# A change to a kernel

A Trainium2 kernel in raw Bass. Each change is traced through the code before it is run; then its result is given, and at the end why.

## The inputs

From the reference program:

~~~python
kernel_name = 'mk_seq_preln_d1_jaxref_r4_5a07e1'
~~~

The reference program's inputs, by name, type and shape:

~~~text
L0_attn_x: float32 [8, 1024, 256]
L0_attn_W_q: float32 [256, 256]
L0_attn_W_k: float32 [256, 256]
L0_attn_W_v: float32 [256, 256]
L0_attn_W_o: float32 [256, 256]
L0_attn_log_c: float32 []
L0_attn_beta: float32 []
L0_attn_attention_bias: float32 []
L0_ffn_kernel: bfloat16 [256, 256]
L0_ffn_input_scale: float32 [1]
L0_ffn_kernel_scale: float32 [1]
L0_ffn_bias: bfloat16 [256]
~~~

## The kernel

This version passes the check below. Parts that the changes do not touch are left out, as marked.

~~~python
import math
from contextlib import ExitStack
import concourse.bass as bass
from concourse import mybir
ALU = mybir.AluOpType
ACT = mybir.ActivationFunctionType
AX = mybir.AxisListType
F32 = mybir.dt.float32
BF16 = mybir.dt.bfloat16
I32 = mybir.dt.int32
P = 128
ACT_SET = "natural_log_exp_and_others"
EPS = 1e-5
# ... lines 14 to 17 left out
B, S, D = 8, 1024, 256
H, DH = 16, 16
HG, HPG = 4, 4
GT = 4
GTOK = GT * P
NG = B * S // GTOK
KT = S // P
RD = 18
RU = 19
HB = 32
NS = 16
VW = DH + NS
PW = 2 * DH + NS
STEPS = HG * KT
N = NG * STEPS
UNIT = 4
RING = 4
FLT_MAX = 3.4028234e38
BOTH = 2
EARLY = 4
PROJECT_SLOTS = 35
FINISH_SLOTS = 34
PROJECT_USES = {("X", 0): (4, BOTH), ("X", 1): (5, BOTH),
                ("M", 0): (7, BOTH), ("M", 1): (8, BOTH), ("M", 2): (9, BOTH), ("M", 3): (10, BOTH),
                ("M", 4): (11, BOTH), ("M", 5): (12, BOTH), ("M", 6): (13, BOTH), ("M", 7): (15, BOTH),
# ... lines 43 to 50 stand in the diff
              ("R", 3): (20, BOTH)}
SECOND_USES = dict(PROJECT_USES)
SECOND_USES.update({("R", i): (24 + i, 0 if i in (3, 6) else BOTH) for i in range(8)})
SECOND_USES.update({("A", 0): (27, 1), ("A", 1): (30, 1)})
FIRST_FILLS = ([("X", 0, 0, 6), ("X", 0, 1, 7)] + [("M", 0, i, (2, 3, 4, 5, 6, 7, 2, 3)[i]) for i in range(8)]
               + [("X", 1, 0, 4), ("X", 1, 1, 5)] + [("M", 1, i, (6, 7, 2, 3, 4, 5, 6, 7)[i]) for i in range(8)]
               + [("R", 0, 4, 4), ("R", 0, 0, 5)]
               + [("R", 0, i, bank) for i, bank in ((5, 6), (1, 7), (6, 6), (2, 7), (7, 6), (3, 7))])
FIRST_PLACE = {(kind, n, i): j for j, (kind, n, i, bank) in enumerate(FIRST_FILLS)}
class Shared:
    pass
class Steps:
    def __init__(self, eng, sem, start):
        self.eng, self.sem, self.start, self.n = eng, sem, start, 0
    def __call__(self, ins):
        ins.then_inc(self.sem, 1)
        self.n += 1
        self.eng.wait_ge(self.sem, self.start + self.n)
    def mark(self, ins):
        ins.then_inc(self.sem, 1)
        self.n += 1
    def settle(self):
        self.eng.wait_ge(self.sem, self.start + self.n)
# ... lines 74 to 80 left out
def _sb(nc, ctx, name, shape, dt=F32):
    return ctx.enter_context(nc.sbuf_tensor(name, shape, dt))
def _sem(nc, ctx, name):
    return ctx.enter_context(nc.semaphore(name))
def setup_stage(nc, ctx, g, scratch, kraw, kval, ktmp, ktmp2):
# ... lines 86 to 90 left out
    w_in, s_in, k_in = (_sem(nc, ctx, n) for n in ("w_in", "s_in", "k_in"))
    consts, wt_ps, sc_ps, wt_done = (_sem(nc, ctx, n) for n in ("consts", "wt_ps", "sc_ps", "wt_done"))
    v_steps, to_act, to_dve, g_steps, const_rdy = (
        _sem(nc, ctx, n) for n in ("v_steps", "to_act", "to_dve", "g_steps", "const_rdy"))
    own = {}
    def sync(sp):
        for k, w in enumerate((g.W_q, g.W_k, g.W_v, g.W_o)):
            sp.dma_start(wraw[:, k], w.rearrange("(c p) d -> p c d", p=P)).then_inc(w_in, 16)
        for k, a in enumerate((g.log_c, g.beta, g.attention_bias, g.input_scale, g.kernel_scale)):
            sp.dma_start(srow[0:1, k:k + 1], a.rearrange("(a n) -> a n", a=1)).then_inc(s_in, 16)
        sp.dma_start(brow, g.ffn_bias.rearrange("(a n) -> a n", a=1)).then_inc(s_in, 16)
# ... lines 102 to 104 left out
        step = Steps(pool, g_steps, 0)
# ... lines 106 to 117 left out
    def tensor(pe):
        pe.wait_ge(consts, 4)
        pe.wait_ge(w_in, 16 * 4)
        for k in range(4):
            for oc in range(2):
                for dc in range(2):
                    ins = pe.transpose(g.ps[:, 2 + k, dc * D + oc * P:dc * D + oc * P + P],
# ... lines 125 to 147 left out
    def vector(v):
        step = Steps(v, v_steps, 0)
        v.wait_ge(sc_ps, 2)
        step(v.tensor_copy(t[:, 0:5], g.ps[:, 0, 0:5]))
        step.mark(v.tensor_copy(g.bias_b[:, :], g.ps[:, 1, 0:D]))
        step(v.tensor_scalar(t[:, 20:22], t[:, 0:2], -1.0, None, ALU.mult))
        v.tensor_tensor(t[:, 6:8], t[:, 0:2], t[:, 20:22], ALU.min).then_inc(to_act, 1)
        step(v.tensor_scalar(t[:, 22:24], t[:, 0:2], 0.0, None, ALU.max))
        v.wait_ge(to_dve, 2)
        v.tensor_tensor(g.sc[:, 0:2], t[:, 22:24], t[:, 10:12], ALU.add).then_inc(to_act, 1)
        v.wait_ge(to_act, 2)
        v.wait_ge(to_dve, 4)
        step(v.reciprocal(t[:, 24:25], t[:, 13:14]))
        step(v.tensor_scalar(t[:, 25:26], t[:, 24:25], g.C_SP, t[:, 13:14], ALU.mult, ALU.add))
        step(v.tensor_scalar(g.SQC, t[:, 25:26], 0.5, None, ALU.mult))
        step(v.reciprocal(g.ISQC, g.SQC))
        step(v.tensor_scalar(g.NEGB, g.C_BP, g.ISQC, -1.0, ALU.mult, ALU.mult))
        step(v.tensor_scalar(g.M2SC, g.SQC, -2.0, None, ALU.mult))
        step(v.tensor_scalar(t[:, 19:20], t[:, 2:3], -1.0, None, ALU.mult))
        step(v.tensor_tensor(t[:, 18:19], t[:, 19:20], t[:, 19:20], ALU.subtract))
        step(v.tensor_scalar(t[:, 14:15], g.ISQC, -EPS, None, ALU.add))
        v.tensor_scalar(t[:, 15:16], t[:, 14:15], g.SQC, None, ALU.mult).then_inc(to_act, 1)
        v.wait_ge(to_dve, 7)
        step(v.tensor_tensor(t[:, 26:27], t[:, 16:17], t[:, 17:18], ALU.subtract))
        step(v.tensor_scalar(g.ZS, t[:, 26:27], g.ISQC, 0.5, ALU.mult, ALU.mult))
        step(v.reciprocal(g.INV_SIN, t[:, 3:4]))
        step(v.reciprocal(g.INV_SK, t[:, 4:5]))
        step(v.tensor_scalar(g.S_OUT, t[:, 3:4], t[:, 4:5], None, ALU.mult))
        v.sem_inc(const_rdy, 1)
        own["v"] = step.n
    def vector_kernel(v):
        step = Steps(v, v_steps, own["v"])
# ... lines 180 to 196 left out
def root_guess(v, step, x, y):
    step(v.tensor_scalar(y.bitcast(I32), x.bitcast(I32), -0.5, SEED, ALU.mult, ALU.add))
def newton(v, step, x, y, t, times):
    for _ in range(times):
        step(v.tensor_tensor(t, y, y, ALU.mult))
        step(v.scalar_tensor_tensor(t, t, -0.5, x, ALU.mult, ALU.mult))
        step(v.scalar_tensor_tensor(y, t, 1.5, y, ALU.add, ALU.mult))
# ... lines 204 to 206 left out
    def add(self, key):
        self.place[key] = len(self.place)
# ... lines 209 to 212 left out
def at(table, slot, half):
    return [key for key, where in table.items() if where == (slot, half) or (half, where) == (1, (slot, BOTH))]
def begun(table, slot):
    return [key for key, where in table.items() if where == (slot, BOTH)]
def halves(part, items):
    items = list(items)
    return items if part is None else items[:len(items) // 2] if part == 0 else items[len(items) // 2:]
def project_stage(nc, ctx, g, a, uses):
    def sb(name, shape, dt=F32):
        return _sb(nc, ctx, name, shape, dt)
    xt = sb("xt", [P, GT, D])
    stats, mv = sb("stats", [P, GT, 6]), sb("mv", [P, GT, 2])
    veps, rstd, rtmp = (sb(n, [P, GT]) for n in ("veps", "rstd", "rtmp"))
# ... lines 226 to 228 left out
    ss, y, y2 = (sb(n, [P, GT, 3 * H]) for n in ("ss", "y", "y2"))
# ... lines 230 to 239 left out
    (x1_in, p_filled, p_copied, a_filled, squared, reduced, p_steps, zeroed) = (
        _sem(nc, ctx, "pr_" + n) for n in (
            "x1_in", "p_filled", "p_copied", "a_filled", "squared", "reduced", "p_steps", "zeroed"))
# ... lines 243 to 249 left out
    OWN = {0: 9, 1: 10, 9: 2, 11: 2, 13: 2, 16: 3, 17: 4, 18: 6, 19: 2, 20: 6, 21: 5, 22: 4}
    PER = sum(OWN.values())
    def pool_zero(pool, setup):
        step = Steps(pool, zeroed, 0)
# ... lines 254 to 264 left out
    def sync(sp, n, k):
        if k == 6 and n + 1 < NG:
            sp.wait_ge(a.b7_filled, uses.after(("X", n, 1)))
            sp.dma_start(xt[:, :, :], g.x_g[n + 1]).then_inc(x_in, 16)
        if k == 34:
            b, u = n // 2, n % 2
            toks = slice(u * GTOK, (u + 1) * GTOK)
            kts = slice(u * GT, (u + 1) * GT)
            if n == 0:
                sp.wait_ge(p_copied, len(FIRST_FILLS))
            else:
                sp.wait_ge(a.b7_copied, uses.after(("R", n, 3 if n == 1 else 7)))
            sp.dma_start(g.q_d[b, :, :, toks], a.q_T[:, n % 3]).then_inc(a.stored, 16)
            sp.dma_start(g.k_d[b, :, :, toks], a.k_T[:, b % 2, :, toks]).then_inc(a.stored, 16)
            sp.wait_ge(v_rdy, 2 * n + 2)
            sp.dma_start(g.v_d[b, :, kts, :], a.vals[:, b % 2, kts].rearrange("p k c r -> p k (c r)")).then_inc(
                a.stored, 16)
            sp.wait_ge(rows_rdy, 2 * n + 2)
            sp.dma_start(g.rk_d[b, :, :, kts], a.rk[:, b % 2, :, kts]).then_inc(a.stored, 16)
    def first_sync(sp, which):
# ... lines 285 to 288 left out
        else:
            sp.wait_ge(p_filled, FIRST_PLACE["X", 0, 1] + 1)
            sp.dma_start(xt[:, :, :], g.x_g[2]).then_inc(x_in, 16)
    def fill(pe, n, key, bank, part=None):
        kind, i = key
        if kind == "X":
            for t in halves(part, range(GT)):
                ins = pe.transpose(bank[:, t * P:(t + 1) * P], x_of(n)[:, t, i * P:(i + 1) * P], g.ident[:, :])
        elif kind == "M":
            t, half = i // 2, i % 2
            for dc in halves(part, range(2)):
                ins = pe.matmul(bank[:, 0:384], xnT[:, dc, t * P:(t + 1) * P],
                                g.wT[:, dc, half * 384:(half + 1) * 384], start=dc == 0, stop=dc == 1)
        elif kind == "R":
            qk, hg = i // HG, i % HG
            for t in halves(part, range(GT)):
                ins = pe.transpose(bank[:, t * P:(t + 1) * P],
                                   rows[:, qk, t, hg * HPG:(hg + 1) * HPG, :].rearrange("p h r -> p (h r)"),
                                   g.ident[:, :])
        elif i == 0:
            pe.wait_ge(amax_rdy, n + 1)
            ins = pe.transpose(bank[0:2 * H, 0:P], amax[:, :], g.ident[:, :])
        else:
            pe.wait_ge(amax_r_rdy, n + 1)
            ins = pe.transpose(bank[0:1, 0:2 * H], amax_r[:, :], g.ident[0:2 * H, 0:2 * H])
        return ins
    def tensor(pe, n, key, part=None):
        kind, i = key
        if part != 1:
            if uses.before((kind, n, i)):
                pe.wait_ge(a.b7_copied, uses.before((kind, n, i)))
            else:
                pe.wait_ge(p_copied, len(FIRST_FILLS))
            if kind == "X" and i == 0:
                pe.wait_ge(xn_rdy, n + 1)
            if kind == "R" and i % HG == 0:
                pe.wait_ge(rows_rdy, 2 * n + 2 - i // HG)
        ins = fill(pe, n, key, g.ps[:, 7, :], part)
        if part != 0:
            ins.then_inc(a.b7_filled, 1)
    def first_tensor(pe, j):
        kind, n, i, bank = FIRST_FILLS[j]
        emptied = [k + 1 for k in range(j) if FIRST_FILLS[k][3] == bank]
        if kind == "M":
            emptied.append(FIRST_PLACE["X", n, 1] + 1)
        if emptied:
            pe.wait_ge(p_copied, max(emptied))
        if kind == "X":
            pe.wait_ge(xn_rdy, n + 1)
        if kind == "R":
# ... lines 339 to 345 stand in the diff
    def first_scalar(act, j):
        kind, n, i, bank = FIRST_FILLS[j]
        src = g.ps[:, bank, :]
        act.wait_ge(p_filled, j + 1)
        if kind == "X":
            act.activation(xnT[:, i, :], src, ACT.Copy).then_inc(p_copied, 1)
        elif kind == "M":
            t, half = i // 2, i % 2
            act.activation(qkv_of(n)[:, t, 24 * half:24 * (half + 1), :].rearrange("p h d -> p (h d)"),
                           src[:, 0:384], ACT.Copy).then_inc(p_copied, 1)
            if half == 1:
                act.wait_ge(p_copied, j + 1)
# ... lines 358 to 360 left out
        else:
            qk, hg = i // HG, i % HG
            dst = a.k_T[:, 0, hg, 0:GTOK] if qk else a.q_T[:, 0, hg, :]
            act.activation(dst, src, ACT.Copy).then_inc(p_copied, 1)
    def copy(v, n, key):
        kind, i = key
        b, u = n // 2, n % 2
        if n:
# ... lines 369 to 375 stand in the diff
        elif kind == "M":
            t, half = i // 2, i % 2
            v.tensor_copy(qkv[:, t, 24 * half:24 * (half + 1), :].rearrange("p h d -> p (h d)"),
                          bank[:, 0:384]).then_inc(a.b7_copied, 1)
        elif kind == "R":
            qk, hg = i // HG, i % HG
            if i == 0 and n >= 3:
                v.wait_ge(a.pv_done, STEPS * (n - 2))
                v.wait_ge(a.stored, 64 * n)
            if qk == 0:
                v.tensor_copy(a.q_T[:, n % 3, hg, :], bank).then_inc(a.b7_copied, 1)
            else:
                v.tensor_copy(a.k_T[:, b % 2, hg, u * GTOK:(u + 1) * GTOK], bank).then_inc(a.b7_copied, 1)
        elif i == 0:
            v.tensor_reduce(amax_r[:, :], bank[0:2 * H, 0:P], AX.X, ALU.max).then_inc(amax_r_rdy, 1)
# ... lines 391 to 412 left out
    def scalar(act, n, k):
        if k == 20:
            act.wait_ge(n_rdy, n + 1)
            act.activation(e[:, :, :], nrm[:, :, :], ACT.Exp, scale=g.M2SC).then_inc(e_rdy, 1)
    def first_vector(v, n, step):
        for t in range(GT):
            v.wait_ge(squared, GT * n + t + 1)
            v.tensor_reduce(ss[:, t, :], squares(t).rearrange("p (h d) -> p h d", d=DH), AX.X, ALU.add).then_inc(
# ... lines 421 to 434 left out
    def vector(v, n, k, first=None):
        b, u = n // 2, n % 2
        step = first or Steps(v, d_steps, PER * (n - 2) + sum(count for slot, count in OWN.items() if slot < k))
        xt, qkv = x_of(n), qkv_of(n)
# ... lines 439 to 454 left out
        if k == 2:
            for t in range(GT):
                ins = v.tensor_scalar(xt[:, t, :], xt[:, t, :], mv[:, t, 0:1], rstd[:, t:t + 1],
# ... lines 458 to 498 left out
        if k == 22:
            if n >= 4:
                v.wait_ge(a.stored, 64 * n)
# ... lines 502 to 505 left out
            v.tensor_reduce(amax[:, :], a4[:, :, :].rearrange("p t h -> p h t"), AX.X, ALU.max).then_inc(amax_rdy, 1)
# ... lines 507 to 513 left out
    p.pool_zero, p.sync, p.tensor, p.copy, p.scalar, p.vector = pool_zero, sync, tensor, copy, scalar, vector
    p.first_sync, p.first_tensor, p.first_largest, p.await_largest = first_sync, first_tensor, first_largest, await_largest
    p.first_scalar, p.first_vector, p.p_steps = first_scalar, first_vector, p_steps
    p.v_rdy, p.p_copied = v_rdy, p_copied
    return p
def finish_stage(nc, ctx, g, prefix, on, b7_filled, b7_copied, uses):
    def sb(name, shape, dt=F32):
        return _sb(nc, ctx, prefix + name, shape, dt)
    xt = sb("xt", [P, GT, D])
    sq = sb("osq", [P, GT, H, DH])
    ss, y, y2 = (sb("o" + n, [P, GT, H]) for n in ("ss", "y", "y2"))
    ocT = sb("ocT", [P, 2, GTOK])
    x1 = sb("x1", [P, GT, D])
    stats, mv = sb("stats", [P, GT, 6]), sb("mv", [P, GT, 2])
    veps, rstd, rtmp, rmax = (sb(n, [P, GT]) for n in ("veps", "rstd", "rtmp", "rmax"))
    xb, xq = sb("xb", [P, GT, D], BF16), sb("xq", [P, GT, D], BF16)
    scaled = sq
    xqT, yb = xb[:, :, :].rearrange("p t d -> p (t d)").rearrange("p (c n) -> p c n", c=2), xq
    vf, sp1, sp2 = xt[:, :, :].rearrange("p t d -> p (t d)"), sq[:, :, :, :].rearrange("p t h d -> p (t h d)"), \
        ocT[:, :, :].rearrange("p c n -> p (c n)")
    (f_in, oc_rdy, xq_rdy, yb_rdy, res_rdy, res_out, steps_v) = (_sem(nc, ctx, prefix + n) for n in (
        "in", "oc", "xq", "yb", "res", "out", "steps_v"))
    psb = g.ps[:, 7, :].bitcast(BF16)
    OWN = {3: 1, 4: 2, 6: 11, 20: 9, 21: 10, 22: 4, 23: 2, 24: 2, 27: 2, 32: 1}
    PER = sum(OWN.values())
# ... lines 539 to 545 stand in the diff
            sp.dma_start(g.out_g[n], x1[:, :, :]).then_inc(res_out, 16)
    def tensor(pe, n, key, part=None):
        kind, i = key
        bank = g.ps[:, 7, :]
        if part != 1:
            if uses.before((kind, n, i)):
                pe.wait_ge(b7_copied, uses.before((kind, n, i)))
            if kind == "T" and i == 0:
                pe.wait_ge(oc_rdy, n + 1)
            if kind == "Q":
                pe.wait_ge(xq_rdy, n + 1)
        if kind == "T":
            for t in halves(part, range(GT)):
                ins = pe.transpose(bank[:, t * P:(t + 1) * P],
                                   scaled[:, t, i * 8:(i + 1) * 8, :].rearrange("p h d -> p (h d)"), g.ident[:, :])
        elif kind == "W":
            for a in halves(part, range(2)):
                t = 2 * i + a
                for dc in range(2):
                    ins = pe.matmul(bank[:, a * D:(a + 1) * D], ocT[:, dc, t * P:(t + 1) * P],
                                    g.woT[:, dc, :], start=dc == 0, stop=dc == 1)
        elif kind == "Q":
            for dc in halves(part, range(2)):
                for t in range(GT):
                    ins = pe.transpose(psb[:, dc * GTOK + t * P:dc * GTOK + (t + 1) * P],
                                       xq[:, t, dc * P:(dc + 1) * P], g.ident_b[:, :])
        else:
            for a in halves(part, range(2)):
                t = 2 * i + a
                for dc in range(2):
                    ins = pe.matmul(bank[:, a * D:(a + 1) * D], xqT[:, dc, t * P:(t + 1) * P],
                                    g.kq[:, dc, :], start=dc == 0, stop=dc == 1)
        if part != 0:
            ins.then_inc(b7_filled, 1)
    def copy(v, n, key):
        kind, i = key
        bank = g.ps[:, 7, :]
        v.wait_ge(b7_filled, uses.after((kind, n, i)))
        two = slice(2 * i, 2 * i + 2)
        if kind == "T":
            v.tensor_copy(ocT[:, i, :], bank).then_inc(b7_copied, 1)
        elif kind == "W":
            if i == 0:
                v.wait_ge(f_in, 16 * (n + 1))
                if n >= 1:
                    v.wait_ge(res_out, 16 * n)
            v.tensor_tensor(x1[:, two, :].rearrange("p t d -> p (t d)"),
                            xt[:, two, :].rearrange("p t d -> p (t d)"), bank, ALU.add).then_inc(b7_copied, 1)
        elif kind == "Q":
            v.tensor_copy(xqT[:, :, :], psb.rearrange("p (c n) -> p c n", c=2)).then_inc(b7_copied, 1)
        else:
            v.tensor_scalar(yb[:, two, :].rearrange("p t d -> p (t d)"), bank, g.S_OUT, None,
                            ALU.mult).then_inc(b7_copied, 1)
    def vector(v, n, k, on_rdy=None):
        step = Steps(v, steps_v, PER * n + sum(count for slot, count in OWN.items() if slot < k))
# ... lines 601 to 616 left out
        if k == 20:
            v.wait_ge(b7_copied, uses.after(("W", n, 1)))
# ... lines 619 to 639 left out
        if k == 25:
            v.tensor_tensor(xq[:, :, :].rearrange("p t d -> p (t d)"), sp2, sp1, ALU.subtract).then_inc(xq_rdy, 1)
        if k == 27:
            step(v.tensor_reduce(rmax[:, :], xt[:, :, :], AX.X, ALU.max, apply_absolute_value=True))
            step(v.tensor_scalar(rmax[:, :], rmax[:, :], FLT_MAX / 464.001, 0.0, ALU.mult, ALU.mult))
        if k == 32:
            v.wait_ge(b7_copied, uses.after(("Y", n, 1)))
            step(v.tensor_tensor(yb[:, :, :], yb[:, :, :], g.bias_b[:, :].unsqueeze(1).broadcast_to([P, GT, D]),
                                 ALU.add))
            for t in range(GT):
                ins = v.scalar_tensor_tensor(x1[:, t, :], yb[:, t, :], rmax[:, t:t + 1], x1[:, t, :],
# ... lines 651 to 658 stand in the diff
    with ExitStack() as ctx:
        def sb(name, shape, dt=F32):
            return _sb(nc, ctx, name, shape, dt)
        a = Shared()
        a.q_T = sb("q_T", [P, 3, HG, GTOK])
        a.k_T = sb("k_T", [P, 2, HG, S])
        a.vals = sb("vals", [P, 2, KT, H // 2, PW])
# ... lines 666 to 668 left out
        U = sb("U", [P, RING, HPG, GTOK])
        OTs = sb("OTs", [P, GTOK])
        den = sb("den", [P, GT * HPG])
        on = sb("on", [P, GT, H, DH])
        cm = sb("cm", [P, NG * HG])
        past, red, ones_c = sb("past", [P, 1]), sb("red", [P, 2]), sb("ones_c", [P, 1])
        names = ("d_rdy", "freed", "exp_done", "pv_done", "ot_done", "on_done", "open_rdy", "b7_filled",
                 "b7_copied", "stored", "m_rdy", "past_rdy", "sum_steps", "max_steps",
                 "flag_ps", "ln_open", "rqb_in")
        (d_rdy, freed, exp_done, a.pv_done, ot_done, on_done, a.open_rdy, a.b7_filled, a.b7_copied,
         a.stored, m_rdy, past_rdy, sum_steps, max_steps, flag_ps, ln_open, rqb_in) = (
# ... lines 680 to 692 stand in the diff
            return found
        def projected(G, s):
            slots = [(2, k) for k in ([], [], [0, 1], [2, 3])[s]] if G == 0 and s < 4 else [(2, STEPS * G + s)]
            slots += [(n, STEPS * (G + 2 - n) + s + EARLY) for n in range(3, NG)]
            return [(n, k) for n, k in slots if 0 <= k < PROJECT_SLOTS]
# ... lines 698 to 704 stand in the diff
            first_use[n] = len(uses.place)
# ... lines 706 to 718 stand in the diff
        flat = finish.sq[:, :, :, :].rearrange("p t h d -> p (t h d)")
        setup = setup_stage(nc, ctx, g, U[:, 0:2].rearrange("p r h q -> p (r h q)"), finish.xb[:, 0:2, :],
                            flat[:, 0:2 * D], flat[:, 2 * D:], finish.ocT[:, 0, :])
        KERNEL_STEP = 12
        def split(n):
            return n // STEPS, (n % STEPS) // KT, n % KT
        def banks(n):
# ... lines 726 to 736 left out
        with nc.Block() as block:
            @block.sync
            def _(sp):
                def load_rq(x):
                    G, hg = x // HG, x % HG
                    b, u = G // 2, G % 2
                    if hg == 0:
                        sp.wait_ge(a.stored, 64 * (G + 1))
# ... lines 745 to 748 left out
                    sp.dma_start(rqb[:, :, :], rq.unsqueeze(0).broadcast_to([P, HPG, GTOK])).then_inc(rqb_in, 16)
# ... lines 750 to 752 left out
                setup.sync_kernel(sp)
                project.first_sync(sp, 2)
                project.sync(sp, 0, 34)
                load_rq(0)
                for n in range(N):
                    G, s = n // STEPS, n % STEPS
                    if n % KT == UNIT and n + KT < N:
# ... lines 760 to 773 stand in the diff
                project.pool_zero(pool, setup)
            @block.tensor
            def _(pe):
                def turned(n, i):
                    if n == 0:
                        pe.wait_ge(project.p_copied, FIRST_PLACE["R", n, i] + 1)
                    else:
                        pe.wait_ge(a.b7_copied, uses.after(("R", n, i)))
                def distances(n, second):
# ... lines 783 to 789 left out
                    if second and n >= 1:
                        pe.wait_ge(freed, n)
                    if not second and n >= 2:
                        pe.wait_ge(freed, n - 1)
                    for i in range(2):
                        h = 2 * second + i
                        ins = pe.matmul(g.ps[:, 2 * pair + i, :], a.k_T[HB * h:HB * h + RD, b % 2, hg, kt * P:(kt + 1) * P],
                                        a.q_T[HB * h:HB * h + RD, G % 3, hg, :], start=True, stop=True)
                    if second:
                        ins.then_inc(d_rdy, 1)
                def values(n):
                    G, hg, kt = split(n)
                    b = G // 2
                    pe.wait_ge(exp_done, n + 1)
                    pe.wait_ge(project.v_rdy, 2 * (2 * b + kt // 4 + 1))
                    if n == 0:
                        pe.wait_ge(project.p_copied, FIRST_PLACE["R", 0, 7] + 1)
                    if kt == 0 and n >= KT:
                        pe.wait_ge(ot_done, n // KT)
                    for h in range(HPG):
                        ins = pe.matmul(g.ps[HB * h:HB * h + VW, 6, :], a.vals[:, b % 2, kt, (hg * HPG + h) // 2, DH * (h % 2):DH * (h % 2) + VW],
                                        U[:, n % RING, place(n, h), :], start=kt == 0, stop=kt == KT - 1)
                    ins.then_inc(pv_done, 1)
                def turn_sums(G, hg):
                    x = HG * G + hg
                    pe.wait_ge(a.b7_copied, uses.before(("S", G, hg)))
                    pe.wait_ge(ot_done, x + 1)
                    for t in range(GT):
                        ins = pe.transpose(g.ps[:, 7, t * P:(t + 1) * P], OTs[:, t * P:(t + 1) * P], g.ident[:, :])
                    ins.then_inc(a.b7_filled, 1)
                def use(kind, n, i, part=None):
                    if kind == "S":
                        turn_sums(n, i)
                    elif (kind, i) in FINISH_USES:
                        finish.tensor(pe, n, (kind, i), part)
                    else:
                        project.tensor(pe, n, (kind, i), part)
                def keep_busy(used):
                    pe.wait_ge(a.b7_copied, used)
                    pe.matmul(g.ps[:, 7, 0:D], g.ident[:, :], g.woT[:, 0, :], start=True, stop=True)
                setup.tensor(pe)
                for j, (kind, n, i, bank) in enumerate(FIRST_FILLS):
                    if (kind, n, i) == ("M", 0, 0):
                        setup.await_weights(pe)
                    if (kind, n, i) == ("R", 0, 4):
                        project.first_largest(pe, 0)
# ... lines 836 to 845 stand in the diff
                        distances(n + 1, 1)
# ... lines 847 to 853 stand in the diff
                        use(*key)
                    if n == 2:
                        distances(n + 2, 0)
                    for key in both:
                        use(*key, 0)
                    unused = n > 2 and not in_step(G, s, 0) + in_step(G, s, 1)
                    if unused:
                        keep_busy(first_use[n])
                    if n >= 1:
                        values(n - 1)
                    for key in in_step(G, s, 1):
                        use(*key, 1 if key in both else None)
# ... lines 866 to 873 stand in the diff
            @block.scalar
            def _(act):
                act.preload_act_table_set(ACT_SET)
                exponent = act.alloc_register("exponent")
                def first_copies(kinds, n, numbers):
                    for j, (kind, m, i, bank) in enumerate(FIRST_FILLS):
                        if kind in kinds and m == n and i in numbers:
# ... lines 881 to 883 left out
                def log(n, is_open):
                    if is_open:
                        act.wait_ge(freed, n + 1)
                        act.activation(U[:, n % RING], U[:, n % RING], ACT.Ln, scale=-2.0, bias=1.0).then_inc(ln_open, 1)
                    else:
# ... lines 889 to 891 left out
                        act.activation(U[:, n % RING].rearrange("p b n -> p (b n)"), chunk(n), ACT.Ln,
                                       scale=-2.0 / EPS, bias=1.0).then_inc(freed, 1)
                def power(n, *logs):
                    for done in logs:
                        act.wait_ge(done, n + 1)
                    act.activation(U[:, n % RING], U[:, n % RING], ACT.Exp, scale=exponent).then_inc(exp_done, 1)
                def unit(n0, is_open):
# ... lines 899 to 902 left out
                        project.scalar(act, 1, 20)
                    for n in range(n0, n0 + UNIT):
                        G, s = n // STEPS, n % STEPS
                        if is_open and n > n0:
                            power(n - 1, ln_open)
                        log(n, is_open)
                        if not is_open and n > n0:
# ... lines 910 to 916 stand in the diff
                                power(n0 - 1, freed, ln_open)
                            act.sem_inc(ln_open, UNIT)
                        for m, k in projected(G, s):
                            project.scalar(act, m, k)
                setup.scalar_weights(act)
                first_copies("X", 0, range(2))
# ... lines 923 to 929 left out
                act.activation(past[:, :], g.NEGB, ACT.Exp, scale=math.log(2.0 * U_EXACT + 1.0)).then_inc(past_rdy, 1)
                act.reg_load(exponent, g.NEGB[0:1, :].bitcast(I32))
                first_copies("R", 0, (4, 0))
                for n0 in range(0, N, UNIT):
                    o = opened(n0)
                    act.wait_ge(a.open_rdy, flags_of(n0))
                    hold(act, passed_act)
                    is_open = act.value_load(a.opens[0:1, o:o + 1], min_val=0, max_val=1)
                    with act.If(is_open > 0):
                        unit(n0, True)
# ... lines 940 to 945 stand in the diff
                first.mark(v.memset(ones_c[:, :], 1.0))
                def bound(n):
                    G, hg, kt = split(n)
                    if n >= RING:
                        v.wait_ge(pv_done, n - RING + 1)
                    for h in range(HPG):
                        ins = v.tensor_scalar(U[:, n % RING, place(n, h), :], rqb[:, h, :],
                                              a.rk[:, (G // 2) % 2, hg * HPG + h, kt:kt + 1],
                                              1.0 / EPS, ALU.mult, ALU.min)
                    ins.then_inc(m_rdy, 1)
                def clamp(n):
# ... lines 957 to 959 left out
                    v.tensor_tensor(all4, all4, chunk(n), ALU.mult).then_inc(freed, 1)
                def copy_sums(x):
                    v.wait_ge(pv_done, KT * (x + 1))
                    if x >= 1:
                        v.wait_ge(a.b7_filled, uses.after(("S", (x - 1) // HG, (x - 1) % HG)))
                    v.tensor_copy(OTs[:, :], g.ps[:, 6, :]).then_inc(ot_done, 1)
                def normalise(G, hg):
# ... lines 967 to 970 left out
                    v.wait_ge(a.b7_filled, uses.after(("S", G, hg)))
# ... lines 972 to 974 left out
                    for odd in range(2):
                        v.tensor_tensor(on[:, :, hg * HPG + odd:(hg + 1) * HPG:2, :],
                                        pairs[:, :, odd * (2 * VW - DH):odd * (2 * VW - DH) + DH].rearrange(
                                            "p (t c) r -> p t c r", t=GT),
                                        den[:, odd::2].rearrange("p (t c) -> p t c", t=GT).unsqueeze(3).broadcast_to(
                                            [P, GT, HPG // 2, DH]), ALU.mult).then_inc(on_done, 1)
                    v.wait_ge(on_done, 2 * x + 2)
                    v.sem_inc(a.b7_copied, 1)
                def copy(kind, n, i):
                    if kind == "S":
                        normalise(n, i)
                    elif (kind, i) in FINISH_USES:
                        finish.copy(v, n, (kind, i))
                    else:
                        project.copy(v, n, (kind, i))
                def unit(n0, is_open):
                    for n in range(n0, n0 + UNIT):
# ... lines 992 to 996 left out
                            copy(*key)
                        for key in in_step(G, s, 1):
                            copy(*key)
                        if n % KT == 0 and n >= KT:
                            copy_sums(n // KT - 1)
                        for m, k in finished(G, s):
# ... lines 1003 to 1008 stand in the diff
                    project.vector(v, 0, k, first)
                setup.vector(v)
                for k in range(3):
                    project.vector(v, 1, k, first)
                project.first_vector(v, 0, first)
                for i in range(2):
                    project.copy(v, 0, ("A", i))
                project.first_vector(v, 1, first)
                for n0 in range(0, N, UNIT):
# ... lines 1018 to 1020 left out
                    is_open = v.value_load(a.opens[0:1, o:o + 1], min_val=0, max_val=1)
                    with v.If(is_open > 0):
                        v.wait_ge(rqb_in, 16 * (n0 // KT + 1))
                        bound(n0)
                        clamp(n0)
                        unit(n0, True)
                    with v.Else():
                        v.sem_inc(m_rdy, UNIT)
# ... lines 1029 to 1039 stand in the diff
                v.wait_ge(max_steps, 2)
                v.tensor_scalar(red[:, 0:1], red[:, 0:1], past[:, :], None, ALU.is_gt).then_inc(max_steps, 1)
                v.wait_ge(max_steps, 3)
                v.tensor_tensor(red[:, 0:1], red[:, 0:1], red[:, 1:2], ALU.add).then_inc(max_steps, 1)
                v.wait_ge(flag_ps, 1)
                v.tensor_copy(g.flag[:, :], g.ps[0:1, 7, 0:1]).then_inc(max_steps, 1)
def emit_general(nc, g):
    with ExitStack() as ctx:
# ... lines 1048 to 1053 left out
        X, Z, T = sb("X", [P, S]), sb("Z", [P, S]), sb("T", [P, S])
        WT = sb("WT", [P, KT, P])
        Og, rsum = sb("Og", [P, DH]), sb("rsum", [P, 1])
        gin, p_rdy, v_rdy, a_rdy, gout = (_sem(nc, ctx, "ge_" + n) for n in ("in", "p_rdy", "v_rdy", "a_rdy", "out"))
        passed_sp = _sem(nc, ctx, "ge_passed_sp")
        gv, ga, ga_ones = (_sem(nc, ctx, "ge_" + n) for n in ("v_steps", "a_steps", "ones"))
        GIN = 16 * 4
        def steps(eng, body, stored=None):
            needed = eng.value_load(g.flag[0:1, 0:1], min_val=0, max_val=2 * P)
            with eng.If(needed > 0):
# ... lines 1064 to 1069 left out
                if stored is not None:
                    eng.wait_ge(stored, 16 * (B * H * KT + 1))
        with nc.Block() as block:
            @block.sync
            def _(sp):
# ... lines 1075 to 1092 left out
            def _(pe):
                def body(b, hg, c, odd, t, n):
# ... lines 1095 to 1104 left out
                    for k in range(KT):
                        ins = pe.transpose(g.ps[:, 5 + k // 4, (k % 4) * P:(k % 4 + 1) * P], Z[:, k * P:(k + 1) * P],
# ... lines 1107 to 1109 left out
                    for k in range(KT):
                        ins = pe.matmul(g.ps[:, 7, 0:DH + 1], WT[:, k, :], Vs[:, k, :], start=k == 0, stop=k == KT - 1)
# ... lines 1112 to 1114 left out
            def _(act):
# ... lines 1116 to 1167 left out
        on = _sb(nc, ctx, "rf_on", [P, GT, H, DH])
        uses = Uses()
# ... lines 1170 to 1174 left out
        finish = finish_stage(nc, ctx, g, "rf_", on, b7_filled, b7_copied, uses)
# ... lines 1176 to 1210 left out
def layer_kernel(nc, x, W_q, W_k, W_v, W_o, log_c, beta, attention_bias, ffn_w, input_scale, kernel_scale,
# ... lines 1212 to 1217 left out
    g.out_g = out.rearrange("b (u t p) d -> (b u) p t d", t=GT, p=P)
# ... lines 1219 to 1223 left out
    with ExitStack() as root:
        def sb(name, shape, dt=F32):
            return root.enter_context(nc.sbuf_tensor(name, shape, dt))
        g.ident = sb("ident", [P, P])
        g.ident_b = sb("ident_b", [P, P], BF16)
        g.sel = sb("sel", [P, P])
        g.wT = sb("wT", [P, 2, 3 * D])
        g.woT = sb("woT", [P, 2, D])
        g.kq = sb("kq", [P, 2, D], BF16)
        g.bias_b = sb("bias_b", [P, D], BF16)
        g.flag = sb("flag", [1, 1], I32)
        g.ps = root.enter_context(nc.psum_tensor("ps", [P, 8, 512], F32))
        g.sc = sb("sc", [P, 16])
        (g.C_SP, g.C_BP, g.SQC, g.ISQC, g.NEGB, g.ZS, g.M2SC, g.EAB, g.INV_SIN, g.INV_SK, g.S_OUT) = (
            g.sc[:, k:k + 1] for k in range(11))
# ... lines 1239 to 1260 left out
~~~

## The check

Each version is built for the chip and then run in the instruction-level simulator with its race detector on. The run must end, and the outputs must be finite and agree with the reference within bounds. A version can fail by a data race, a semaphore race, a deadlock, NaN or inf, wrong values, a read of memory that it has not written, or a refusal by the build. The simulator fills memory that was never written with NaN and refuses most reads of bytes that still belong to an earlier tile.

## Change 1, to the kernel above

~~~diff
--- before.py
+++ after.py
@@ -43,8 +43,11 @@
                 ("R", 0): (25, BOTH), ("R", 1): (26, BOTH), ("R", 2): (27, 0), ("A", 0): (27, 1),
                 ("R", 3): (28, BOTH), ("R", 4): (29, BOTH), ("R", 5): (31, 0), ("A", 1): (31, 1),
                 ("R", 6): (32, BOTH), ("R", 7): (33, BOTH)}
+TOLD = 12
 FINISH_USES = {("T", 0): (12, BOTH), ("T", 1): (13, BOTH), ("W", 0): (14, BOTH), ("W", 1): (15, BOTH),
                ("Q", 0): (30, BOTH), ("Y", 0): (31, 0), ("Y", 1): (31, 1)}
+SHORT_USES = dict(FINISH_USES)
+SHORT_USES.update({("Q", 0): (27, BOTH), ("Y", 0): (28, 0), ("Y", 1): (28, 1)})
 SUM_STEPS = 10
 FIRST_USES = {("R", 4): (2, 0), ("A", 0): (2, 0), ("A", 1): (2, 1), ("R", 5): (3, BOTH), ("R", 6): (6, BOTH),
               ("R", 7): (14, BOTH), ("R", 0): (16, BOTH), ("R", 1): (17, BOTH), ("R", 2): (19, BOTH),
@@ -339,7 +342,9 @@
             pe.wait_ge(rows_rdy, 2 * n + 2 - i // HG)
         fill(pe, n, (kind, i), g.ps[:, bank, :]).then_inc(p_filled, 1)
     def first_largest(pe, i):
-        fill(pe, 0, ("A", i), g.ps[:, i, :]).then_inc(a_filled, 1)
+        if i == 0:
+            pe.wait_ge(p_copied, FIRST_PLACE["M", 1, 7] + 1)
+        fill(pe, 0, ("A", i), g.ps[:, 6 + i, :]).then_inc(a_filled, 1)
     def await_largest(pe):
         pe.wait_ge(amax_r_rdy, 1)
         pe.wait_ge(o_steps, 1)
@@ -369,7 +374,7 @@
             bank = g.ps[:, 7, :]
             v.wait_ge(a.b7_filled, uses.after((kind, n, i)))
         else:
-            bank = g.ps[:, i, :]
+            bank = g.ps[:, 6 + i, :]
             v.wait_ge(a_filled, i + 1)
         if kind == "X":
             v.tensor_copy(xnT[:, i, :], bank).then_inc(a.b7_copied, 1)
@@ -539,7 +544,7 @@
     def sync(sp, n, k):
         if k == 2:
             if n >= 1:
-                sp.wait_ge(res_rdy, n)
+                sp.wait_ge(steps_v, PER * (n - 1) + sum(count for slot, count in OWN.items() if slot <= 27))
             sp.dma_start(xt[:, :, :], g.x_g[n]).then_inc(f_in, 16)
         if k == 33:
             sp.wait_ge(res_rdy, n + 1)
@@ -651,8 +656,126 @@
                                              ALU.add, ALU.add)
             ins.then_inc(res_rdy, 1)
         assert step.n == OWN.get(k, 0), (k, step.n)
+    (l_steps, l_scaled, l_filled, l_act, l_vec) = (
+        _sem(nc, ctx, prefix + "last_" + n) for n in ("steps", "scaled", "filled", "act", "vec"))
+    LAST_OWN = {27: 1, 28: 2, 29: 7, 30: 4}
+    LAST = NG - 1
+    def last_early(v, k):
+        step = Steps(v, l_steps, sum(count for slot, count in LAST_OWN.items() if slot < k))
+        last_heads(v, step, slice(0, TOLD), [k])
+        assert step.n == LAST_OWN.get(k, 0), (k, step.n)
+    def last_heads(v, step, hs, pieces):
+        count = hs.stop - hs.start
+        if 27 in pieces:
+            step(v.tensor_tensor(sq[:, :, hs, :], on[:, :, hs, :], on[:, :, hs, :], ALU.mult))
+        if 28 in pieces:
+            step(v.tensor_reduce(ss[:, :, hs], sq[:, :, hs, :], AX.X, ALU.add))
+            step(v.tensor_scalar(ss[:, :, hs], ss[:, :, hs], EPS * EPS, None, ALU.max))
+        if 29 in pieces:
+            root_guess(v, step, ss[:, :, hs], y[:, :, hs])
+            newton(v, step, ss[:, :, hs], y[:, :, hs], y2[:, :, hs], 2)
+        if 30 in pieces:
+            newton(v, step, ss[:, :, hs], y[:, :, hs], y2[:, :, hs], 1)
+            step(v.tensor_scalar(y[:, :, hs], y[:, :, hs], g.ZS, 1.0, ALU.mult, ALU.min))
+        if 31 in pieces:
+            v.tensor_tensor(scaled[:, :, hs, :], on[:, :, hs, :],
+                            y[:, :, hs].unsqueeze(3).broadcast_to([P, GT, count, DH]), ALU.mult).then_inc(l_scaled, 1)
+    def last_sync(sp):
+        for half in range(2):
+            two = slice(2 * half, 2 * half + 2)
+            sp.wait_ge(res_rdy, LAST + half + 1)
+            sp.dma_start(g.out_g[LAST][:, two, :], x1[:, two, :]).then_inc(res_out, 16)
+        sp.wait_ge(res_out, 16 * (NG + 1))
+    def last_tensor(pe, keep_busy):
+        def turn(i, bank):
+            for t in range(GT):
+                ins = pe.transpose(g.ps[:, bank, t * P:(t + 1) * P],
+                                   scaled[:, t, i * 8:(i + 1) * 8, :].rearrange("p h d -> p (h d)"), g.ident[:, :])
+            ins.then_inc(l_filled, 1)
+        pe.wait_ge(l_scaled, 1)
+        turn(0, 0)
+        keep_busy(5, 8)
+        pe.wait_ge(l_scaled, 2)
+        turn(1, 1)
+        pe.wait_ge(l_vec, 1)
+        for t in range(GT):
+            pe.wait_ge(l_act, 1 + t // 2)
+            for dc in range(2):
+                ins = pe.matmul(g.ps[:, 2 + t, 0:D], ocT[:, dc, t * P:(t + 1) * P], g.woT[:, dc, :],
+                                start=dc == 0, stop=dc == 1)
+            ins.then_inc(l_filled, 1)
+        pe.wait_ge(l_act, 2)
+        keep_busy(1, 24)
+        pe.wait_ge(xq_rdy, NG)
+        turned = g.ps[:, 6, :].bitcast(BF16)
+        for dc in range(2):
+            for t in range(GT):
+                ins = pe.transpose(turned[:, dc * GTOK + t * P:dc * GTOK + (t + 1) * P],
+                                   xq[:, t, dc * P:(dc + 1) * P], g.ident_b[:, :])
+        ins.then_inc(l_filled, 1)
+        pe.wait_ge(l_vec, 2)
+        pe.wait_ge(l_act, 3)
+        for t in range(GT):
+            for dc in range(2):
+                ins = pe.matmul(g.ps[:, t // 2, (t % 2) * D:(t % 2 + 1) * D], xqT[:, dc, t * P:(t + 1) * P],
+                                g.kq[:, dc, :], start=dc == 0, stop=dc == 1)
+            if t % 2 == 1:
+                ins.then_inc(l_filled, 1)
+    def last_scalar(act):
+        act.wait_ge(l_filled, 1)
+        act.activation(ocT[:, 0, :], g.ps[:, 0, :], ACT.Copy).then_inc(l_act, 1)
+        act.wait_ge(l_filled, 2)
+        act.activation(ocT[:, 1, 2 * P:], g.ps[:, 1, 2 * P:], ACT.Copy).then_inc(l_act, 1)
+        act.wait_ge(l_filled, 7)
+        act.activation(xqT[:, 1, :], g.ps[:, 6, :].bitcast(BF16)[:, GTOK:], ACT.Copy).then_inc(l_act, 1)
+        for half in range(2):
+            act.wait_ge(l_filled, 8 + half)
+            act.activation(yb[:, 2 * half:2 * half + 2, :].rearrange("p t d -> p (t d)"), g.ps[:, half, :], ACT.Copy,
+                           scale=g.S_OUT).then_inc(l_act, 1)
+    def last_vector(v):
+        step = Steps(v, l_steps, sum(LAST_OWN.values()))
+        last_heads(v, step, slice(TOLD, H), range(27, 32))
+        v.wait_ge(l_filled, 2)
+        v.tensor_copy(ocT[:, 1, 0:2 * P], g.ps[:, 1, 0:2 * P]).then_inc(l_vec, 1)
+        v.wait_ge(f_in, 16 * NG)
+        v.wait_ge(res_out, 16 * LAST)
+        for t in range(GT):
+            v.wait_ge(l_filled, 3 + t)
+            step(v.tensor_tensor(x1[:, t, :], xt[:, t, :], g.ps[:, 2 + t, 0:D], ALU.add))
+            step.mark(v.bn_stats(stats[:, t, :], x1[:, t, :]))
+        step.settle()
+        for t in range(GT):
+            step.mark(v.bn_aggr(mv[:, t, :], stats[:, t, :]))
+        step.settle()
+        step(v.tensor_scalar(veps[:, :], mv[:, :, 1], EPS, None, ALU.add))
+        root_guess(v, step, veps[:, :], rstd[:, :])
+        newton(v, step, veps[:, :], rstd[:, :], rtmp[:, :], 3)
+        for t in range(GT):
+            step.mark(v.tensor_scalar(xb[:, t, :], x1[:, t, :], mv[:, t, 0:1], rstd[:, t:t + 1],
+                                      ALU.subtract, ALU.mult))
+        step.settle()
+        step(v.tensor_scalar(vf, xb[:, :, :].rearrange("p t d -> p (t d)"), g.INV_SIN, None, ALU.mult))
+        step(v.tensor_scalar(sp1.bitcast(I32), vf.bitcast(I32), 0x7F800000, None, ALU.bitwise_and))
+        step(v.tensor_scalar(sp1, sp1, 2.0 ** -6, 1.5 * 2.0 ** 20, ALU.max, ALU.mult))
+        step(v.tensor_tensor(sp2, vf, sp1, ALU.add))
+        v.tensor_tensor(xq[:, :, :].rearrange("p t d -> p (t d)"), sp2, sp1, ALU.subtract).then_inc(xq_rdy, 1)
+        step(v.tensor_reduce(rmax[:, :], xt[:, :, :], AX.X, ALU.max, apply_absolute_value=True))
+        step(v.tensor_scalar(rmax[:, :], rmax[:, :], FLT_MAX / 464.001, 0.0, ALU.mult, ALU.mult))
+        v.wait_ge(l_filled, 7)
+        v.tensor_copy(xqT[:, 0, :], g.ps[:, 6, :].bitcast(BF16)[:, 0:GTOK]).then_inc(l_vec, 1)
+        for half in range(2):
+            two = slice(2 * half, 2 * half + 2)
+            v.wait_ge(l_act, 4 + half)
+            step(v.tensor_tensor(yb[:, two, :], yb[:, two, :], g.bias_b[:, :].unsqueeze(1).broadcast_to([P, 2, D]),
+                                 ALU.add))
+            for t in range(2 * half, 2 * half + 2):
+                ins = v.scalar_tensor_tensor(x1[:, t, :], yb[:, t, :], rmax[:, t:t + 1], x1[:, t, :],
+                                             ALU.add, ALU.add)
+            ins.then_inc(res_rdy, 1)
     p = Shared()
     p.sync, p.tensor, p.copy, p.vector, p.stored, p.oc_rdy = sync, tensor, copy, vector, res_out, oc_rdy
+    p.last_early, p.last_sync, p.last_tensor = last_early, last_sync, last_tensor
+    p.last_scalar, p.last_vector = last_scalar, last_vector
     p.xt, p.xb, p.sq, p.ocT = xt, xb, sq, ocT
     return p
 def emit_layer(nc, g):
@@ -680,13 +803,14 @@
             _sem(nc, ctx, "at_" + n) for n in names)
         passed_v, passed_act = (_sem(nc, ctx, "at_passed_" + n) for n in ("v", "act"))
         pv_done = a.pv_done
+        LAST = NG - 1
         def in_step(G, s, half):
             found = []
             if s % KT == SUM_STEPS % KT and half == 0:
                 x = HG * G + (s - SUM_STEPS) // KT
                 if 0 <= x < NG * HG and G < NG:
                     found.append(("S", x // HG, x % HG))
-            found += [(kind, n, i) for n, k in finished(G, s) for kind, i in at(FINISH_USES, k, half)]
+            found += [(kind, n, i) for n, k in finished(G, s) for kind, i in at(finish_uses(n), k, half)]
             found += [(kind, n, i) for n, k in projected(G, s) for kind, i in at(project_uses(n), k, half)]
             if G == 0:
                 found += [(kind, 1, i) for kind, i in at(FIRST_USES, s, half)]
@@ -698,7 +822,11 @@
         def project_uses(n):
             return SECOND_USES if n == 2 else PROJECT_USES
         def finished(G, s):
-            return [(n, k) for n, k in ((G - 2, s + STEPS), (G - 1, s)) if n >= 0 and 0 <= k < FINISH_SLOTS]
+            slots = [(n, STEPS * (G - 1 - n) + s) for n in range(LAST - 1)]
+            slots += [(LAST - 1, k) for k in {29: (29, 32), 30: (30, 33)}.get(s, (s,)) if G == LAST]
+            return [(n, k) for n, k in slots if 0 <= k < FINISH_SLOTS]
+        def finish_uses(n):
+            return SHORT_USES if n == LAST - 1 else FINISH_USES
         uses = Uses()
         first_use = {}
         for n in range(N):
@@ -706,13 +834,7 @@
             for half in range(2):
                 for key in in_step(n // STEPS, n % STEPS, half):
                     uses.add(key)
-        LAST = NG - 1
-        after = [(n, k) for s in range(FINISH_SLOTS) for n, k in ((LAST - 1, s + STEPS), (LAST, s))
-                 if k < FINISH_SLOTS]
-        tail = [(kind, n, i) for n, k in after for half in range(2) for kind, i in at(FINISH_USES, k, half)]
-        tail.insert(0, ("S", LAST, HG - 1))
-        for key in tail:
-            uses.add(key)
+        uses.add(("S", LAST, HG - 1))
         project = project_stage(nc, ctx, g, a, uses)
         finish = finish_stage(nc, ctx, g, "fi_", on, a.b7_filled, a.b7_copied, uses)
         a.x1 = finish.xt
@@ -760,14 +882,14 @@
                         load_rq(n // KT + 1)
                     if n == 21:
                         project.sync(sp, 1, 34)
+                    if n == N - 3:
+                        finish.sync(sp, LAST, 2)
                     for m, k in finished(G, s):
                         finish.sync(sp, m, k)
                     for m, k in projected(G, s):
                         project.sync(sp, m, k)
-                for m, k in after:
-                    finish.sync(sp, m, k)
+                finish.last_sync(sp)
                 sp.wait_ge(a.stored, 64 * NG)
-                sp.wait_ge(finish.stored, 16 * NG)
             @block.gpsimd
             def _(pool):
                 setup.pool_first(pool)
@@ -836,10 +958,10 @@
                     project.first_tensor(pe, j)
                     if (kind, n, i) == ("R", 0, 0):
                         project.first_largest(pe, 1)
-                        project.await_largest(pe)
                         distances(0, 0)
                         distances(0, 1)
                         distances(1, 0)
+                        project.await_largest(pe)
                 for n in range(N):
                     G, s = n // STEPS, n % STEPS
                     if n + 1 < N:
@@ -847,7 +969,7 @@
                     if n != 2:
                         distances(n + 2, 0)
                     both = [(kind, m, i) for m, k in projected(G, s) for kind, i in begun(project_uses(m), k)]
-                    both += [(kind, m, i) for m, k in finished(G, s) for kind, i in begun(FINISH_USES, k)]
+                    both += [(kind, m, i) for m, k in finished(G, s) for kind, i in begun(finish_uses(m), k)]
                     if G == 0:
                         both += [(kind, 1, i) for kind, i in begun(FIRST_USES, s)]
                     for key in in_step(G, s, 0):
@@ -866,8 +988,12 @@
                     if unused:
                         keep_busy(first_use[n])
                 values(N - 1)
-                for key in tail:
-                    use(*key)
+                use("S", LAST, HG - 1)
+                def keep_busy_again(bank, times):
+                    for _ in range(times):
+                        pe.matmul(g.ps[:, bank, 0:D], g.ident[:, :], g.woT[:, 0, :], start=True, stop=True)
+                pe.wait_ge(freed, N)
+                finish.last_tensor(pe, keep_busy_again)
                 pe.wait_ge(max_steps, 4)
                 pe.wait_ge(a.b7_copied, len(uses.place))
                 pe.matmul(g.ps[0:1, 7, 0:1], red[:, 0:1], ones_c[:, :], start=True, stop=True).then_inc(flag_ps, 1)
@@ -910,7 +1036,6 @@
                             power(n - 1, freed)
                         if not is_open and n == 0:
                             other_copies()
-                        if not is_open and n == 1:
                             project.scalar(act, 1, 20)
                         if not is_open and n == n0:
                             if n0:
@@ -940,6 +1065,7 @@
                     with act.Else():
                         unit(n0, False)
                 power(N - 1, freed, ln_open)
+                finish.last_scalar(act)
             @block.vector
             def _(v):
                 first = Steps(v, project.p_steps, 0)
@@ -1003,6 +1129,8 @@
                             finish.vector(v, m, k)
                         for m, k in projected(G, s):
                             project.vector(v, m, k)
+                        if G == LAST:
+                            finish.last_early(v, s)
                         if n == KERNEL_STEP:
                             setup.vector_kernel(v)
                 for k in range(3):
@@ -1029,11 +1157,7 @@
                         unit(n0, False)
                 copy_sums(NG * HG - 1)
                 normalise(LAST, HG - 1)
-                for m, k in after:
-                    for half in range(2):
-                        for kind, i in at(FINISH_USES, k, half):
-                            copy(kind, m, i)
-                    finish.vector(v, m, k)
+                finish.last_vector(v)
                 v.wait_ge(past_rdy, 1)
                 v.tensor_scalar(red[:, 1:2], g.NEGB, -EXPONENT_MAX / THETA_MAX, None, ALU.is_lt).then_inc(max_steps, 1)
                 v.tensor_reduce(red[:, 0:1], cm[:, :], AX.X, ALU.max).then_inc(max_steps, 1)
~~~

### Trace

1. Hunks in order.
- TOLD=12; SHORT_USES moves Q to slot 27 and Y to 28.
- `first_largest` and the n==0 branch of `copy` move from banks 0/1 to banks 6/7, with a wait on `p_copied`.
- `finish.sync` slot 2 waits on `steps_v` instead of `res_rdy`.
- New `last_*` functions use sq, on, ss, y, ocT, x1, xb, xq, banks 0..6 and five `last_` semaphores.
- `finished` and `finish_uses` change; the tail uses shrink to ("S",15,3).
- SP issues `finish.sync(sp, LAST, 2)` at n=509 and ends with `last_sync`.
- PE: `await_largest` moves after three distances; `last_tensor` replaces the tail.
- ACT: `project.scalar(act,1,20)` moves from n==1 to n==0; `last_scalar` is added.
- DVE: `last_early` and `last_vector` are added.

2. Do the largest-value transposes now collide on banks 6/7? The M,1 fills use banks 6,7,2,3,4,5,6,7, so M1,6 and M1,7 are the last users. FIRST_PLACE["M",1,7] is 19, so the wait is for 20 copies: 2+8+2+8. The next fill of bank 6 is ("R",0,5), after `await_largest`, which waits `amax_r_rdy` 1 and `o_steps` 1. The first covers DVE's read of bank 6. The reader of bank 7 is in left-out lines, but the `o_steps` wait precedes R,0,1 in bank 7 as it formerly protected bank 1. Distances use banks 0 to 5, none of which A now touches, so their earlier place is sound.

3. Can the new wait for 20 copies deadlock? PE already waited for M1,4 and M1,5 copies before R,0,4 and R,0,0. ACT's copies of M1,6 and M1,7 depend on fills issued earlier. ACT's squaring before them (lines 358-360) is left out; any wait there on a DVE reduction of group 1 would matter, since DVE does `first_vector(v,1)` after the A copies. `squares(t)` is indexed by t alone; its storage is unseen, so no fault is shown.

4. `finish.sync`: may xt be overwritten too early? The wait is PER*(n-1) plus every OWN up to slot 27, that is PER*n-1, since OWN[32]=1. xt is read by W copies (14, 15), the vf work, and the slot 27 reduction; slot 32 reads yb, bias_b, rmax and x1 only. `steps_v` rises on DVE alone and slot 27's steps are waited. For LAST, SP issues at s=29 of G=15; DVE passes slot 27 of n=14 at s=27. Closed.

5. `finished`: for G=15, s=0 gives (13,32),(14,0); s=1 gives (13,33),(14,1); s=29 gives 29 and 32; s=30 gives 30 and 33; s=31 gives 31. Every slot of n=14 up to 33 is met once. Slots 30, 31, 33 own no steps, so running 32 early keeps the Steps starts right.
Q at 27 follows `xq_rdy` from slot 25; Y at 28 follows the Q copy; slot 32 waits `uses.after(("Y", n, 1))`. The sets `begun`, `in_step` and `copy` all use the same keys, so bank 7 counts agree. S falls at s=2, 10, 18, 26, not 27 or 28.

6. `last_early`: are heads 0..11 ready? S for hg 0,1,2 of group 15 runs at s=10,18,26, and `normalise` waits `on_done`. At s=27 sq is squared into; sp1 (the same bytes) was last read in slot 25, and DVE has since waited on the Q fill, which PE did after `xq_rdy`. Step counts: 27 gives 1, 28 gives 2, 29 gives 1+6=7, 30 gives 3+1=4, matching LAST_OWN; total 14. s=31 writes scaled with no step and increments `l_scaled`. `last_vector` starts at 14. Both If branches emit the same counts.

7. `last_tensor` banks. `freed` >= 512 means every distance chunk has been consumed, so banks 0..5 are free. turn(0) writes bank 0, heads 0..7, after `l_scaled` 1, while DVE writes sq heads 12..15: disjoint elements. The filler goes to bank 5, later overwritten with start. turn(1) needs heads 8..15 and waits 2. W for t=0,1 needs ocT[:,0] (`l_act` 1) and ocT[:,1,0:256] (`l_vec` 1); t=2,3 needs `l_act` 2. The filler in bank 1 comes after `l_act` 2 and `l_vec` 1, so both readers are done. Bank 6 was emptied by `copy_sums(63)`, awaited through `ot_done` 64. Y reuses banks 0/1 after their readers, and each start group closes before the next opens in that bank.

8. Is a bank shared by two engines? On `l_filled` 2, ACT reads `g.ps[:, 1, 2 * P:]` while DVE reads `g.ps[:, 1, 0:2 * P]`; on 7, both read halves of bank 6. The Trainium skill's PSUM page says that ScalarE and VectorE reading one bank and quadrant together collide on silicon, disjoint columns included. Nothing orders the two reads. On the simulated check, two reads carry no write, so this is a data race only if its detector counts read with read. The printed lines do not settle that, and this remains the strongest doubt.

9. Semaphore values in the tail: `l_filled` reaches 1, 2, 3..6, 7, 8, 9; DVE waits 2, 3+t, 7; ACT waits 1, 2, 7, 8, 9. `l_act` gives 1..5; DVE waits 4 and 5. `res_rdy` is 15 before, then 16 and 17; the SP waits are 16 and 17. `res_out` is 240 before the x1 write, and the final wait is 272, the full total of 17 stores. No wait stands at 256, where two stores could mix.

10. Aliases in the tail. ocT serves as sp2 after `l_filled` 6, when the W matmuls are done. sq serves as sp1 after both turns. xqT is xb, overwritten after DVE's vf read through `xq_rdy` and `l_filled` 7. yb is xq, written by ACT after the transposes. rmax reduces xt, which still holds vf. bias_b and rmax are written before use. ACT `Copy` with scale=S_OUT reads a [P,1] operand, which the ScalarE page allows; bf16 goes to SBUF.

11. The moved `project.scalar(act,1,20)` waits `n_rdy` 2. The open path already calls it before its step loop, so the value cannot depend on later ACT work. The flag matmul still waits all bank 7 copies, with S the last. SP's removed wait on 16*NG is covered by 272.

12. No certain fault was found. The riskiest accesses are the concurrent reads of banks 1 and 6; for data, the early xt load is closed by the `steps_v` wait. The forecast is a pass, with a bank conflict as the main alternative.

Verdict before the run: it passes the check (chance of passing: 69 in 100).

### Result

The version failed with a data race.

~~~text
PsumBankConflict: PSUM bank conflict (core 0): Activation READ(ps) and the earlier DVE READ(ps) both use PSUM bank 1, partitions 0-31, and nothing orders them: the earlier instruction is DVE instruction #2779 and engine Activation is only synchronized with DVE instructions through #2778.
Prior Instruction I-33904 : DVE TensorCopy wait:S[fi_last_filled]>=2 out=[dt.float32@fi_ocT_set+512:[[1024, 128], [1, 256]]] in=[dt.float32@ps_set+512:[[4096, 128], [1, 256]]]  update:S[fi_last_vec]++1
Current Instruction I-17695 : ACT Activation wait:S[fi_last_filled]>=2 out=[dt.float32@fi_ocT_set+768:[[1024, 128], [1, 256]]] in=[dt.float32@ps_set+768:[[4096, 128], [1, 256]], 0, 1, 0] func=ActivationFunctionType.Copy  update:S[fi_last_act]++1
~~~

## Trying a fix

Step 8 found this: DVE #2779 and the Activation both read bank 1 after `fi_last_filled` reaches 2, and ACT knows DVE only through #2778. The bank 6 pair at 7 has the same slip. ACT must wait for `l_vec` 1 and 2, which those DVE copies already raise.

~~~diff
--- before.py
+++ after.py
@@ -726,6 +726,8 @@
         act.activation(ocT[:, 0, :], g.ps[:, 0, :], ACT.Copy).then_inc(l_act, 1)
         act.wait_ge(l_filled, 2)
+        act.wait_ge(l_vec, 1)
         act.activation(ocT[:, 1, 2 * P:], g.ps[:, 1, 2 * P:], ACT.Copy).then_inc(l_act, 1)
         act.wait_ge(l_filled, 7)
+        act.wait_ge(l_vec, 2)
         act.activation(xqT[:, 1, :], g.ps[:, 6, :].bitcast(BF16)[:, GTOK:], ACT.Copy).then_inc(l_act, 1)
         for half in range(2):
~~~

Each ACT read now follows the DVE read of its bank. Neither DVE copy waits for the ACT copy of that bank, so no cycle arises, and the second `l_vec` increment comes after PE has waited for the first. No count changes. Banks 0 to 5 otherwise have one reader each in the tail. The remaining risk is a fault the first one hid, in the output values or in the left-out readers of the early transposes. Chance of passing: 85 in 100.

The patched version passed the check.

The pass confirms the two added waits together; neither was tested alone, and the patched version was not run on a chip. They cure the fault: each ACT read starts only after the DVE read of the same bank is complete. The price is the overlap of the two halves of each emptying, which the change had split between the engines. Filling a separate bank for each reader in `last_tensor`, with the reads in `last_scalar` and `last_vector` moved to match, would also remove the conflict and would keep the overlap.

## Why change 1 failed

The deciding rule is on the Trainium skill's PSUM page: two engines' accesses conflict by bank and 32-partition quadrant, reads against reads and disjoint columns included.

Before the change, every use in `tail` filled bank 7, and DVE alone emptied it, through `normalise` and `copy`. No second reader existed to be ordered.

The shared release lets the two reads overlap on silicon (not run): for ScalarE reads beside VectorE reads the page measured error 1004, and mostly wrong data for colliding readers.

The trace in hindsight. Step 8 found the right pair for bank 1, and named bank 6 too. It even stated the rule, then set it aside: "this is a data race only if its detector counts read with read. The printed lines do not settle that". It left open whether the check reports a collision of two reads. The check's text lists a data race and does not name a bank conflict, but the PSUM page says that reads against reads collide. With no wait between the two readers, that pointed the step to a failure.

Step 12 then wrote "No certain fault was found", though the missing order holds on every schedule.

Step 2 leaned on "as it formerly protected bank 1", an appeal to the earlier code rather than a closing line.

To carry over. When a change lets two engines access the same 32-partition quadrant of one PSUM bank, look for waits that order the two accesses; disjoint columns and the absence of a write do not remove the conflict.
